# Attention pipeline: the q/k split runs across two steps, with the causal rotation sum and split residuals moved to the vector engine

A Trainium2 kernel in raw Bass, reviewed for correctness before it was run.

## The reference

~~~python
import numpy as np
import jax
import jax.numpy as jnp
def _softmax(x, axis=-1):
    return jax.nn.softmax(x, axis=axis)
def _gelu(x):
    return jax.nn.gelu(x, approximate=True)
def _silu(x):
    return jax.nn.silu(x)
def _sigmoid(x):
    return jax.nn.sigmoid(x)
def _layernorm(x, axis=-1, eps=1e-05):
    m = jnp.mean(x, axis=axis, keepdims=True)
    v = jnp.var(x, axis=axis, keepdims=True)
    return (x - m) / jnp.sqrt(v + eps)
def _scatter_add(tgt, idx, src, axis=0):
    return tgt.at[idx].add(src)
def _segment_sum(src, seg, n):
    return jax.ops.segment_sum(src, seg, n)
kernel_name = 'mk_seq_preln_d2_jaxref_r8_16e28b'
def setup_inputs(seed: int=0):
    np.random.seed(seed)
    _w = jnp.asarray
    def _L0_attn_setup():
        import jax, jax.numpy as jnp
        import numpy as np
        NUM_HEAD = 16
        HIDDEN = 128
        HEAD_DIM = HIDDEN // NUM_HEAD
        key = jax.random.key(seed)
        k1, k2, k3, k4, k5 = jax.random.split(key, 5)
        scale = 0.02
        x = jax.random.normal(k1, (2, 256, HIDDEN), dtype=jnp.float32)
        w_in = jax.random.normal(k2, (3 * HIDDEN, HIDDEN), dtype=jnp.float32) * scale
        b_in = jax.random.normal(k3, (3 * HIDDEN,), dtype=jnp.float32) * scale
        w_out = jax.random.normal(k4, (HIDDEN, HIDDEN), dtype=jnp.float32) * scale
        b_out = jax.random.normal(k5, (HIDDEN,), dtype=jnp.float32) * scale
        return {'x': x, 'w_in': w_in, 'b_in': b_in, 'w_out': w_out, 'b_out': b_out}
    _L0_attn_in = _L0_attn_setup()
    def _L0_ffn_setup():
        import jax, jax.numpy as jnp
        import numpy as np
        E = 8
        D = 128
        DO = 128
        R = 64
        H = 32
        B, T = (8, 256)
        key = jax.random.key(seed)
        ks = jax.random.split(key, 12)
        s = lambda k, shape, fan: jax.random.normal(k, shape, jnp.float32) / np.sqrt(fan)
        return {'x': jax.random.normal(ks[0], (B, T, D), jnp.float32), 'W_base': s(ks[1], (D, DO), D), 'b_base': jnp.zeros((DO,), jnp.float32), 'Wd1': s(ks[2], (E, D, H), D), 'bd1': jnp.zeros((E, H), jnp.float32), 'Wd2': s(ks[3], (E, H, D), H), 'bd2': jnp.zeros((E, D), jnp.float32), 'Wa_down': s(ks[4], (E, D, R), D), 'ba_down': jnp.zeros((E, R), jnp.float32), 'Wa_up': s(ks[5], (E, R, DO), R), 'ba_up': jnp.zeros((E, DO), jnp.float32)}
    _L0_ffn_in = _L0_ffn_setup()
    def _L1_attn_setup():
        import jax, jax.numpy as jnp
        import numpy as np
        N_EMBD = 128
        N_HEAD = 16
        HEAD_DIM = N_EMBD // N_HEAD
        def _rope_tables(T, dim):
            inv_freq = 1.0 / 10000.0 ** (jnp.arange(0, dim, 2, dtype=jnp.float32) / dim)
            t = jnp.arange(T, dtype=jnp.float32)
            freqs = jnp.einsum('i,j->ij', t, inv_freq)
            emb = jnp.concatenate([freqs, freqs], axis=-1)
            return (jnp.cos(emb), jnp.sin(emb))
        def _apply_rope(x, cos, sin):
            x1, x2 = jnp.split(x, 2, axis=-1)
            rotated = jnp.concatenate([-x2, x1], axis=-1)
            return x * cos + rotated * sin
        key = jax.random.key(seed)
        k1, k2, k3 = jax.random.split(key, 3)
        B, T = (4, 256)
        scale = 1.0 / np.sqrt(N_EMBD)
        x = jax.random.normal(k1, (B, T, N_EMBD), dtype=jnp.float32)
        W_attn = jax.random.normal(k2, (N_EMBD, 3 * N_EMBD), dtype=jnp.float32) * scale
        W_proj = jax.random.normal(k3, (N_EMBD, N_EMBD), dtype=jnp.float32) * scale
        return {'x': x, 'W_attn': W_attn, 'W_proj': W_proj}
    _L1_attn_in = _L1_attn_setup()
    def _L1_ffn_setup():
        import jax, jax.numpy as jnp
        import numpy as np
        DIM = 128
        def _reference_tuple_inner(x, W_r, W_k, W_v, mu_r, mu_k):
            B, T, C = x.shape
            x_prev = jnp.concatenate([jnp.zeros((B, 1, C), x.dtype), x[:, :-1, :]], axis=1)
            xr = mu_r * x + (1.0 - mu_r) * x_prev
            xk = mu_k * x + (1.0 - mu_k) * x_prev
            r = jax.nn.sigmoid(jnp.einsum('btc,dc->btd', xr, W_r))
            k = jnp.einsum('btc,dc->btd', xk, W_k)
            k_act = jnp.square(jax.nn.relu(k))
            out = r * jnp.einsum('btc,dc->btd', k_act, W_v)
            new_state = x[:, -1, :]
            return (out, new_state)
        key = jax.random.key(seed)
        ks = jax.random.split(key, 6)
        B, T, C = (8, 256, DIM)
        x = jax.random.normal(ks[0], (B, T, C), dtype=jnp.float32)
        s = 1.0 / np.sqrt(C)
        W_r = jax.random.uniform(ks[1], (C, C), jnp.float32, -s, s)
        W_k = jax.random.uniform(ks[2], (C, C), jnp.float32, -s, s)
        W_v = jax.random.uniform(ks[3], (C, C), jnp.float32, -s, s)
        mu_r = jax.random.uniform(ks[4], (C,), jnp.float32)
        mu_k = jax.random.uniform(ks[5], (C,), jnp.float32)
        return {'x': x, 'W_r': W_r, 'W_k': W_k, 'W_v': W_v, 'mu_r': mu_r, 'mu_k': mu_k}
    _L1_ffn_in = _L1_ffn_setup()
    _d = {'L0_attn_x': _L0_attn_in['x'], 'L0_attn_w_in': _L0_attn_in['w_in'], 'L0_attn_b_in': _L0_attn_in['b_in'], 'L0_attn_w_out': _L0_attn_in['w_out'], 'L0_attn_b_out': _L0_attn_in['b_out'], 'L0_ffn_W_base': _L0_ffn_in['W_base'], 'L0_ffn_b_base': _L0_ffn_in['b_base'], 'L0_ffn_Wd1': _L0_ffn_in['Wd1'], 'L0_ffn_bd1': _L0_ffn_in['bd1'], 'L0_ffn_Wd2': _L0_ffn_in['Wd2'], 'L0_ffn_bd2': _L0_ffn_in['bd2'], 'L0_ffn_Wa_down': _L0_ffn_in['Wa_down'], 'L0_ffn_ba_down': _L0_ffn_in['ba_down'], 'L0_ffn_Wa_up': _L0_ffn_in['Wa_up'], 'L0_ffn_ba_up': _L0_ffn_in['ba_up'], 'L1_attn_W_attn': _L1_attn_in['W_attn'], 'L1_attn_W_proj': _L1_attn_in['W_proj'], 'L1_ffn_W_r': _L1_ffn_in['W_r'], 'L1_ffn_W_k': _L1_ffn_in['W_k'], 'L1_ffn_W_v': _L1_ffn_in['W_v'], 'L1_ffn_mu_r': _L1_ffn_in['mu_r'], 'L1_ffn_mu_k': _L1_ffn_in['mu_k']}
    _x0 = _d['L0_attn_x']
    _d['L0_attn_x'] = jax.random.normal(jax.random.fold_in(jax.random.key(seed), 1), (32, 256, 128), dtype=_x0.dtype)
    del _x0
    return _d
def reference(L0_attn_x, L0_attn_w_in, L0_attn_b_in, L0_attn_w_out, L0_attn_b_out, L0_ffn_W_base, L0_ffn_b_base, L0_ffn_Wd1, L0_ffn_bd1, L0_ffn_Wd2, L0_ffn_bd2, L0_ffn_Wa_down, L0_ffn_ba_down, L0_ffn_Wa_up, L0_ffn_ba_up, L1_attn_W_attn, L1_attn_W_proj, L1_ffn_W_r, L1_ffn_W_k, L1_ffn_W_v, L1_ffn_mu_r, L1_ffn_mu_k):
    def _L0_attn_ref(x, w_in, b_in, w_out, b_out):
        import jax, jax.numpy as jnp
        import numpy as np
        NUM_HEAD = 16
        HIDDEN = 128
        HEAD_DIM = HIDDEN // NUM_HEAD
        B, S, D = x.shape
        qkv = x @ w_in.T + b_in
        q, k, v = jnp.split(qkv, 3, axis=-1)
        def heads(t):
            return t.reshape(B, S, NUM_HEAD, HEAD_DIM).transpose(0, 2, 1, 3)
        q, k, v = (heads(q), heads(k), heads(v))
        scores = jnp.einsum('bhqd,bhkd->bhqk', q, k) / jnp.sqrt(jnp.asarray(HEAD_DIM, dtype=x.dtype))
        attn = jax.nn.softmax(scores, axis=-1)
        out = jnp.einsum('bhqk,bhkd->bhqd', attn, v)
        out = out.transpose(0, 2, 1, 3).reshape(B, S, D)
        return out @ w_out.T + b_out
    def _L0_ffn_ref(x, W_base, b_base, Wd1, bd1, Wd2, bd2, Wa_down, ba_down, Wa_up, ba_up):
        import jax, jax.numpy as jnp
        import numpy as np
        E = 8
        D = 128
        DO = 128
        R = 64
        H = 32
        B, T = (8, 256)
        base = jnp.einsum('btd,do->bto', x, W_base) + b_base
        h = jax.nn.relu(jnp.einsum('btd,edh->ebth', x, Wd1) + bd1[:, None, None, :])
        recon = jnp.einsum('ebth,ehd->ebtd', h, Wd2) + bd2[:, None, None, :]
        losses = jnp.mean((recon - x[None]) ** 2, axis=(2, 3))
        idx = jnp.argmin(losses, axis=0)
        a = jax.nn.relu(jnp.einsum('btd,bdr->btr', x, Wa_down[idx]) + ba_down[idx][:, None, :])
        adapter_out = jnp.einsum('btr,bro->bto', a, Wa_up[idx]) + ba_up[idx][:, None, :]
        return base + adapter_out
    def _L1_attn_ref(x, W_attn, W_proj):
        import jax, jax.numpy as jnp
        import numpy as np
        N_EMBD = 128
        N_HEAD = 16
        HEAD_DIM = N_EMBD // N_HEAD
        def _rope_tables(T, dim):
            inv_freq = 1.0 / 10000.0 ** (jnp.arange(0, dim, 2, dtype=jnp.float32) / dim)
            t = jnp.arange(T, dtype=jnp.float32)
            freqs = jnp.einsum('i,j->ij', t, inv_freq)
            emb = jnp.concatenate([freqs, freqs], axis=-1)
            return (jnp.cos(emb), jnp.sin(emb))
        def _apply_rope(x, cos, sin):
            x1, x2 = jnp.split(x, 2, axis=-1)
            rotated = jnp.concatenate([-x2, x1], axis=-1)
            return x * cos + rotated * sin
        B, T, C = x.shape
        H, D = (N_HEAD, HEAD_DIM)
        qkv = x @ W_attn
        q, k, v = jnp.split(qkv, 3, axis=-1)
        q = q.reshape(B, T, H, D).transpose(0, 2, 1, 3)
        k = k.reshape(B, T, H, D).transpose(0, 2, 1, 3)
        v = v.reshape(B, T, H, D).transpose(0, 2, 1, 3)
        cos, sin = _rope_tables(T, D)
        q = _apply_rope(q, cos, sin)
        k = _apply_rope(k, cos, sin)
        att = jnp.einsum('bhqd,bhkd->bhqk', q, k) * (1.0 / np.sqrt(D))
        causal = jnp.tril(jnp.ones((T, T), dtype=bool))
        att = jnp.where(causal, att, -jnp.inf)
        att = jax.nn.softmax(att, axis=-1)
        y = jnp.einsum('bhqk,bhkd->bhqd', att, v)
        y = y.transpose(0, 2, 1, 3).reshape(B, T, C)
        return y @ W_proj
    def _L1_ffn_ref(x, W_r, W_k, W_v, mu_r, mu_k):
        import jax, jax.numpy as jnp
        import numpy as np
        DIM = 128
        def _reference_tuple_inner(x, W_r, W_k, W_v, mu_r, mu_k):
            B, T, C = x.shape
            x_prev = jnp.concatenate([jnp.zeros((B, 1, C), x.dtype), x[:, :-1, :]], axis=1)
            xr = mu_r * x + (1.0 - mu_r) * x_prev
            xk = mu_k * x + (1.0 - mu_k) * x_prev
            r = jax.nn.sigmoid(jnp.einsum('btc,dc->btd', xr, W_r))
            k = jnp.einsum('btc,dc->btd', xk, W_k)
            k_act = jnp.square(jax.nn.relu(k))
            out = r * jnp.einsum('btc,dc->btd', k_act, W_v)
            new_state = x[:, -1, :]
            return (out, new_state)
        return _reference_tuple_inner(x, W_r, W_k, W_v, mu_r, mu_k)[0]
    x = L0_attn_x
    x = x + _L0_attn_ref(_layernorm(x, axis=-1), L0_attn_w_in, L0_attn_b_in, L0_attn_w_out, L0_attn_b_out)
    x = x + _L0_ffn_ref(_layernorm(x, axis=-1), L0_ffn_W_base, L0_ffn_b_base, L0_ffn_Wd1, L0_ffn_bd1, L0_ffn_Wd2, L0_ffn_bd2, L0_ffn_Wa_down, L0_ffn_ba_down, L0_ffn_Wa_up, L0_ffn_ba_up)
    x = x + _L1_attn_ref(_layernorm(x, axis=-1), L1_attn_W_attn, L1_attn_W_proj)
    x = x + _L1_ffn_ref(_layernorm(x, axis=-1), L1_ffn_W_r, L1_ffn_W_k, L1_ffn_W_v, L1_ffn_mu_r, L1_ffn_mu_k)
    return x
_drawn_inputs = setup_inputs
def setup_inputs(seed=0):
    import zlib
    import numpy as np
    out = dict(_drawn_inputs(seed))
    spreads = {'L0_ffn_b_base': (0.0, 0.1),
     'L0_ffn_bd1': (0.0, 0.1),
     'L0_ffn_bd2': (0.0, 0.1),
     'L0_ffn_ba_down': (0.0, 0.1),
     'L0_ffn_ba_up': (0.0, 0.1)}
    factors = {'L1_ffn_W_r': 4.267, 'L1_ffn_mu_r': 8.0}
    for name, (base, spread) in spreads.items():
        noise = np.random.default_rng([zlib.crc32(name.encode()), seed]).standard_normal(out[name].shape)
        drawn = base * np.exp(spread * noise) if base else spread * noise
        out[name] = jnp.asarray(drawn.astype(out[name].dtype))
    for name, factor in factors.items():
        out[name] = (out[name] * factor).astype(out[name].dtype)
    return out
~~~

## The kernel before

This version passed the check below.

Parts that the change does not touch are left out, as marked.

~~~python
import concourse.bass as bass
from concourse import mybir
from contextlib import ExitStack
F32, BF16, U32 = mybir.dt.float32, mybir.dt.bfloat16, mybir.dt.uint32
ALU, ACT, AX = mybir.AluOpType, mybir.ActivationFunctionType, mybir.AxisListType
NB, T, D = 32, 256, 128
P = 128
NT = T // P
H, HD = 16, 8
NPART = 3
KROWS = NPART * NPART * HD
MROWS = NPART
NBUF = 3
EPS = 1e-5
class Seq:
    def __init__(self, const, turn=None, per_turn=0):
        self.const, self.turn, self.per_turn = const, turn, per_turn
    def __add__(self, k):
        return Seq(self.const + k, self.turn, self.per_turn)
    def __sub__(self, k):
        return self + -k
    def times(self, n, more=0):
        value = self.const * n + more
        return value if self.turn is None else self.turn * (self.per_turn * n) + value
def live(b):
    return b.turn is not None or 0 <= b.const < NB
def begun(b):
    return b.turn is not None or b.const >= 0
def upto(b, per=1, more=None):
    if b.turn is None and b.const >= NB:
        b, more = Seq(NB - 1), None
    return b.times(per, per if more is None else more)
# ... lines 33 to 44 left out
def attention(nc, name, x_sb, x_loaded, w, causal):
    NBUF = 4
    if causal:
        a_chunks = [(0, range(4 * c, 4 * c + 4), P) for c in range(4)]
        a_chunks += [(1, range(2 * c, 2 * c + 2), T) for c in range(8)]
# ... lines 50 to 52 left out
    for region in range(2):
        for ab in range(2):
            for kt in range(NT):
                if causal and kt == 1:
                    b_chunks.append((region, ab, kt, range(4), P))
                else:
                    b_chunks += [(region, ab, kt, range(2), 0), (region, ab, kt, range(2, 4), 0)]
                group_last.append(len(b_chunks) - 1)
    NA, NBC, NG = len(a_chunks), len(b_chunks), len(group_last)
    NP = 6 if causal else 8
    assert NBC % NP == 0 and NA % 2 == 0 and NBC % 2 == 0
    group_of = [next(g for g in range(NG) if group_last[g] >= c) for c in range(NBC)]
    LATE, PV_LATE = 4, 3
    NPOS = NBC + LATE
    at = [group_last[g] + LATE + PV_LATE for g in range(NG)]
    pv_now = [[g for g in range(NG) if at[g] == p] for p in range(NPOS)]
    pv_before = [[g for g in range(NG) if at[g] == NPOS + p] for p in range(NPOS)]
    TRANSPOSE_X, OUT_1, DEN, INVERT, SPREAD, RECIP_T, NORMALISE = 1, 3, 4, 5, 7, 9, 10
    if causal:
        PROJECT_Q, PROJECT_K, ROPE, PROJECT_V, VALUE = 2, 3, (3, 4), 6, 7
        MOVE_QK, ROUND1, REST1, ROUND2, REST2 = 4, 8, 9, 10, 11
        STATS, RSTD, SPLIT_MAX, OUT_PROJECT, UPDATE, CENTRE = 8, 10, 13, 13, 14, 13
    else:
        PROJECT_Q, PROJECT_K, ROPE, PROJECT_V, VALUE = 3, 3, (4, 4), 5, 6
        MOVE_QK, ROUND1, REST1, ROUND2, REST2 = 4, 5, 6, 8, 9
        STATS, RSTD, SPLIT_MAX, OUT_PROJECT, UPDATE, CENTRE = 13, 15, 16, 17, 18, 17
    OUT_0 = at[NG // 2 - 1] + 1
    scratch = nc.dram_tensor(f"{name}_scratch", (NBUF, 3 * NPART - 1, P, T), BF16).ap()
    ctx = ExitStack()
    with ctx:
        def sb(nm, shape, dt=F32):
            return ctx.enter_context(nc.sbuf_tensor(f"{name}_{nm}", shape, dt))
        def sem(nm):
            return ctx.enter_context(nc.semaphore(f"{name}_{nm}"))
        stats = sb("stats", [P, NBUF, NT, 6])
        meanvar = sb("meanvar", [P, NBUF, NT, 2])
        vareps = sb("vareps", [P, NBUF, NT])
        rstd = sb("rstd", [P, NBUF, NT])
        xn = sb("xn", [P, 2, NT, D])
        xnT = sb("xnT", [P, 2, T])
        qk = sb("qk", [P, 2, 2, T])
        roped = sb("roped", [P, 2, 2, T]) if causal else None
        resid = sb("resid", [P, 2, T])
        parts = sb("parts", [P, 2, 2 * NPART, T], BF16)
        qstack = sb("qstack", [P, NBUF, H * T], BF16)
        kstack = sb("kstack", [P, NBUF, H * T], BF16)
        vpad = sb("vpad", [P, NBUF, NT, H * 32])
        negmax = sb("negmax", [P, NBUF, NT, H])
        mresid = sb("mresid", [P, NT, H])
        mparts = sb("mparts", [P, NBUF, NT, NPART, H], BF16)
        maxT = sb("maxT", [NPART * H, NBUF, T], BF16)
        probs = sb("probs", [P, NP, 2 * T])
        outT = sb("outT", [P, 2, 2 * T])
# ... lines 106 to 108 left out
        def bank(nm):
            return ctx.enter_context(nc.psum_tensor(f"{name}_{nm}", [P, 512], F32))
# ... lines 111 to 113 left out
        m0, m1 = bank("m0"), bank("m1")
        maxT_ps = m0[0:NPART * H, 0:T // 2].bitcast(BF16)
        stats_done, meanvar_done, vareps_done, rstd_done, xn_done = map(
            sem, ("stats_done", "meanvar_done", "vareps_done", "rstd_done", "xn_done"))
        xnT_in_m0, xnT_ready = sem("xnT_in_m0"), sem("xnT_ready")
        q_in_m1, k_in_m0, qk_moved, qk_ready = sem("q_in_m1"), sem("k_in_m0"), sem("qk_moved"), sem("qk_ready")
        v_in_psum, v_ready = sem("v_in_psum"), sem("v_ready")
        part_rounded, part_taken, parts_ready, stacks_loaded = map(
            sem, ("part_rounded", "part_taken", "parts_ready", "stacks_loaded"))
        a_scored, a_maxed = sem("a_scored"), sem("a_maxed")
        msplit_step, mparts_ready, maxT_in_m0, maxT_ready, maxrow_loaded = map(
            sem, ("msplit_step", "mparts_ready", "maxT_in_m0", "maxT_ready", "maxrow_loaded"))
        b_scored, exp_done, probs_ready = sem("b_scored"), sem("exp_done"), sem("probs_ready")
        if not causal:
            probs_ready = exp_done
        pv_done, out_moved = sem("pv_done"), sem("out_moved")
# ... lines 130 to 132 left out
        def stack_rows(n, which):
            ap = scratch[n, which * NPART, :, :]
            return bass.AP(ap.tensor, ap.offset,
                           [[which * P * T, NPART], [H * T, NPART * HD], [1, H * T]])
        def strided_pairs(pairs):
            ap = pairs[:, :, 0:HD]
            dims = [list(x) for x in ap.ap]
            return bass.AP(ap.tensor, ap.offset, [dims[0], dims[1], [48, 2], dims[2]])
        parts_stored = sem("parts_stored")
        NSTACK = 2
        apart = sem("apart")
        block = ctx.enter_context(nc.Block())
        @block.sync
        def _(sp):
            def step(s, r):
                b, n = s + 3, (r + 3) % NBUF
                if live(b):
                    sp.wait_ge(parts_ready, upto(b))
                    sp.sem_inc(apart, 1)
                    if begun(b - NBUF):
                        sp.wait_ge(b_scored, upto(b - NBUF, NBC))
                        sp.sem_inc(apart, 1)
                    for slot, first, count in ((0, 0, 2 * NPART), (2 * NPART, NPART, NPART - 1)):
                        sp.dma_start(scratch[n, slot:slot + count, :, :].rearrange("a p t -> p a t"),
                                     parts[:, n % 2, first:first + count, :]).then_inc(parts_stored, 16)
                    sp.wait_ge(parts_stored, b.times(32, 32))
                    sp.sem_inc(apart, 1)
                    if begun(b - 1):
                        sp.wait_ge(stacks_loaded, upto(b - 1, 16 * NSTACK))
                        sp.sem_inc(apart, 1)
                    sp.dma_start(qstack[0:KROWS, n, :], stack_rows(n, 0)).then_inc(stacks_loaded, 16)
# ... lines 164 to 171 left out
            run_steps(sp, step, -3, NB - 2, ahead=4, nbuf=NBUF)
        @block.gpsimd
        def _(pool):
            nc.gpsimd.memset(kstack[64:P, :, :], 1.0).then_inc(consts_set, 1)
            pool.wait_ge(consts_set, 1)
            nc.gpsimd.memset(vpad[:, :, :, :], 0.0).then_inc(consts_set, 1)
            pool.wait_ge(consts_set, 2)
            pairs = vpad[:, :, :, :].rearrange("p n t (g u) -> p (n t) g u", u=64)
            nc.gpsimd.memset(pairs[:, :, :, 8:16], 1.0).then_inc(consts_set, 1)
            nc.gpsimd.memset(pairs[:, :, :, 56:64], 1.0).then_inc(consts_set, 1)
            def mask(b, c):
                region, ab, kt, groups, q0 = b_chunks[c]
                pool.wait_ge(exp_done, upto(b, NBC, c + 1))
                pool.sem_inc(apart, 1)
                n = len(groups)
                tile = probs[:, c % NP, :].rearrange("p (g q) -> p g q", g=n)[:, :, 0:P]
                nc.gpsimd.affine_select(out=tile, in_=tile, compare_op=ALU.is_ge, fill=0.0, base=0,
                                        pattern=[[0, n], [1, P]], channel_multiplier=-1)\
                    .then_inc(probs_ready, 1)
            def rope_sum(s, r, i):
                b, n = s + 3, (r + 3) % NBUF
                if live(b):
                    pool.wait_ge(qk_moved, upto(b, 2, i + 1))
                    nc.gpsimd.tensor_tensor(qk[:, n % 2, i, :], roped[:, i, 0, :], roped[:, i, 1, :], ALU.add)\
                        .then_inc(qk_ready, 1)
            def rest1(s, r):
                b, n = s + 3, (r + 3) % NBUF
                if live(b):
                    pool.wait_ge(part_rounded, upto(b, 2, 1))
                    nc.gpsimd.tensor_tensor(resid[:, :, :], qk[:, n % 2, :, :], parts[:, n % 2, 0::NPART, :],
                                            ALU.subtract).then_inc(part_taken, 1)
            def rest2(s, r):
                b, n = s + 3, (r + 3) % NBUF
                if live(b):
                    pool.wait_ge(part_rounded, upto(b, 2))
                    nc.gpsimd.tensor_tensor(parts[:, n % 2, 2::NPART, :], resid[:, :, :],
                                            parts[:, n % 2, 1::NPART, :], ALU.subtract).then_inc(parts_ready, 1)
            def inverse_spread(s, r):
                b, n = s + 4, r
                if live(b):
                    pool.wait_ge(meanvar_done, upto(b, NT))
                    pool.sem_inc(apart, 1)
                    nc.gpsimd.tensor_scalar(vareps[:, n, :], meanvar[:, n, :, 1], EPS, None, ALU.add).then_inc(vareps_done, 1)
                    pool.wait_ge(vareps_done, b.times(1, 1))
                    pool.sem_inc(apart, 1)
                    nc.gpsimd.tensor_tensor(rstd[:, n, :], vareps[:, n, :], w["neghalf"][:, 0:NT], ALU.pow)\
                        .then_inc(rstd_done, 1)
            def split_max(s, r):
                b, n = s + 1, (r + 1) % NBUF
                if not live(b):
                    return
                pool.wait_ge(a_maxed, upto(b, NA))
                pool.sem_inc(apart, 1)
                m = [mparts[:, n, :, i, :] for i in range(NPART)]
                src = negmax[:, n, :, :]
                nc.gpsimd.tensor_copy(m[0], src).then_inc(msplit_step, 1)
                pool.wait_ge(msplit_step, b.times(3, 1))
                pool.sem_inc(apart, 1)
                nc.gpsimd.tensor_tensor(mresid[:, :, :], src, m[0], ALU.subtract).then_inc(msplit_step, 1)
                pool.wait_ge(msplit_step, b.times(3, 2))
                pool.sem_inc(apart, 1)
                nc.gpsimd.tensor_copy(m[1], mresid[:, :, :]).then_inc(msplit_step, 1)
                pool.wait_ge(msplit_step, b.times(3, 3))
                pool.sem_inc(apart, 1)
                nc.gpsimd.tensor_tensor(m[2], mresid[:, :, :], m[1], ALU.subtract).then_inc(mparts_ready, 1)
            def step(s, r):
                for p in range(NPOS):
                    if causal and p >= LATE and live(s):
                        mask(s, p - LATE)
                    for i in range(2):
                        if causal and p == ROPE[i] + 1:
                            rope_sum(s, r, i)
                    if p == REST1:
                        rest1(s, r)
                    if p == REST2:
                        rest2(s, r)
                    if p == RSTD:
                        inverse_spread(s, r)
                    if p == SPLIT_MAX:
                        split_max(s, r)
            run_steps(pool, step, -4, NB, ahead=4, nbuf=NBUF)
        @block.scalar
        def _(act):
            def move_out(b, n, region):
                if live(b):
                    act.wait_ge(pv_done, upto(b, NG, (region + 1) * NG // 2))
                    nc.scalar.activation(outT[:, n % 2, region * T:(region + 1) * T], bank_o[region][:, 0:T],
                                         ACT.Copy).then_inc(out_moved, 1)
            def exponential(s, r, c):
                if live(s):
                    act.wait_ge(b_scored, upto(s, NBC, c + 1))
                    if c >= NP:
                        act.wait_ge(pv_done, upto(s, NG, group_of[c - NP] + 1))
                    else:
                        if begun(s - 1):
# ... lines 267 to 269 left out
            def step(s, r):
                b, n = s + 3, (r + 3) % NBUF
                for p in range(NPOS):
                    if p == TRANSPOSE_X and live(b):
                        act.wait_ge(xnT_in_m0, upto(b))
                        nc.scalar.activation(xnT[:, n % 2, :], m0[:, 0:T], ACT.Copy).then_inc(xnT_ready, 1)
                    if p == OUT_1:
                        move_out(s - 1, (r - 1) % NBUF, 1)
                    if p >= LATE:
                        exponential(s, r, p - LATE)
                    if p == MOVE_QK and live(b) and not causal:
                        act.wait_ge(q_in_m1, upto(b))
                        nc.scalar.activation(qk[:, n % 2, 0, :], m1[:, 0:T], ACT.Identity,
                                             bias=w["bq_scaled"][:, :], scale=float(HD) ** -0.5).then_inc(qk_ready, 1)
                        nc.scalar.activation(qk[:, n % 2, 1, :], m1[:, T:2 * T], ACT.Identity, bias=w["bk"][:, :])\
                            .then_inc(qk_ready, 1)
                    if p == VALUE and live(b) and causal:
                        act.wait_ge(v_in_psum, upto(b))
                        for t in range(NT):
                            dst = strided_pairs(vpad[:, n, t, :].rearrange("p (g u) -> p g u", u=64))
                            src = m0[:, t * P:(t + 1) * P].rearrange("p (g a d) -> p g a d", a=2, d=HD)
                            nc.scalar.activation(dst, src, ACT.Copy).then_inc(v_ready, 1)
                    if p == ROUND1 and live(b):
                        act.wait_ge(qk_ready, upto(b, 2))
                        if begun(b - 2):
                            act.wait_ge(parts_stored, upto(b - 2, 32))
                        nc.scalar.activation(parts[:, n % 2, 0::NPART, :], qk[:, n % 2, :, :], ACT.Copy)\
                            .then_inc(part_rounded, 1)
                    if p == ROUND2 and live(b):
                        act.wait_ge(part_taken, upto(b))
                        nc.scalar.activation(parts[:, n % 2, 1::NPART, :], resid[:, :, :], ACT.Copy)\
                            .then_inc(part_rounded, 1)
                    if p == SPREAD and live(s - 1):
                        act.wait_ge(recip_done, upto(s - 1))
                        if begun(s - 2):
                            act.wait_ge(recip_in_o1, upto(s - 2))
                        ap = recip[:, (r - 1) % 2, :]
                        each16 = bass.AP(ap.tensor, ap.offset, [*[list(x) for x in ap.ap], [0, 16]])
                        nc.scalar.activation(recip16[:, :, :].rearrange("p a (h c) -> p (a h) c", c=16), each16,
                                             ACT.Copy).then_inc(recip_spread, 1)
                    if p == OUT_0:
                        move_out(s, r, 0)
                b, n = s + 1, (r + 1) % NBUF
                if live(b):
                    act.wait_ge(maxT_in_m0, upto(b))
                    nc.scalar.activation(maxT[:, n, :], maxT_ps, ACT.Copy).then_inc(maxT_ready, 1)
            run_steps(act, step, -3, NB, ahead=4, nbuf=NBUF)
        @block.vector
        def _(dve):
# ... lines 319 to 336 left out
            def centre(s, r):
                b, n = s + 4, r
                if live(b):
                    dve.wait_ge(rstd_done, upto(b))
                    if begun(b - 2):
                        dve.wait_ge(xnT_in_m0, upto(b - 2))
                    for t in range(NT):
                        nc.vector.tensor_scalar(xn[:, n % 2, t, :], x_sb[:, bass.ds(b.times(T, t * P), P)],
                                                meanvar[:, n, t, 0:1], rstd[:, n, t:t + 1],
                                                ALU.subtract, ALU.mult).then_inc(xn_done, 1)
            def rope(s, r, i):
                b = s + 3
                if live(b) and causal:
                    dve.wait_ge((q_in_m1, k_in_m0)[i], upto(b))
                    if begun(b - 1):
                        dve.wait_ge(qk_ready, upto(b - 1, 2))
                    nc.vector.tensor_tensor(roped[:, i, :, :], (m1, m0)[i][:, :].rearrange("p (a t) -> p a t", a=2),
                                            w["rope"][:, i, :, :], ALU.mult).then_inc(qk_moved, 1)
            def value(s, r):
                b, n = s + 3, (r + 3) % NBUF
                if live(b) and not causal:
                    dve.wait_ge(v_in_psum, upto(b))
                    for t in range(NT):
                        dst = strided_pairs(vpad[:, n, t, :].rearrange("p (g u) -> p g u", u=64))
                        src = m0[:, t * P:(t + 1) * P].rearrange("p (g a d) -> p g a d", a=2, d=HD)
                        bias = w["bv"][:, :].rearrange("p (g a d) -> p g a d", a=2, d=HD)
                        nc.vector.tensor_tensor(dst, src, bias, ALU.add).then_inc(v_ready, 1)
            def invert(s, r):
                b, n = s - 1, (r - 1) % NBUF
                if live(b):
                    dve.wait_ge(den_in_o1, upto(b))
                    nc.vector.reciprocal(recip[:, n % 2, :], bank_o[1][:, 0:NT * H]).then_inc(recip_done, 1)
            def normalise(s, r):
                b, n = s - 1, (r - 1) % NBUF
# ... lines 371 to 373 left out
            def update(s, r):
                b = s - 1
                if live(b):
                    dve.wait_ge(y_in_psum, upto(b))
                    tile = x_sb[:, bass.ds(b.times(T), T)]
                    nc.vector.tensor_tensor(tile, m1[:, 0:T], tile, ALU.add).then_inc(x_updated, 1)
            def step(s, r):
                for p in range(NPOS):
                    for i in range(2):
                        if causal and p == ROPE[i]:
                            rope(s, r, i)
                    if p == INVERT:
                        invert(s, r)
                    if p < NA:
                        maxima(s + 1, (r + 1) % NBUF, p)
                    if p == VALUE:
                        value(s, r)
                    if p == NORMALISE:
                        normalise(s, r)
                    if p == UPDATE:
                        update(s, r)
                    if p == STATS:
                        spread(s, r)
                    if p == CENTRE:
                        centre(s, r)
            dve.wait_ge(consts_set, 4)
            if x_loaded is not None:
                dve.wait_ge(x_loaded, 32)
            run_steps(dve, step, -4, NB, ahead=4, nbuf=NBUF)
        @block.tensor
        def _(pe):
            def score_a(b, n, c):
                if not live(b):
                    return
                if c == 0:
# ... lines 409 to 415 left out
                ps = bank_a[c % 2]
                if causal:
                    masked = ps[:, :].rearrange("p (h k) -> p h k", k=keys)[:, :, keys - P:keys]
                    nc.tensor.matmul(masked, w["ident_bf"][:, :], w["mask"][:, 0:len(heads), :],
                                     start=True, stop=False, skip_group_check=True)
                for i, h in enumerate(heads):
                    last = nc.tensor.matmul(
                        ps[:, i * keys:(i + 1) * keys],
                        qstack[0:KROWS, n, h * T + qt * P:h * T + qt * P + P],
                        kstack[0:KROWS, n, h * T:h * T + keys],
                        start=not causal, stop=True, skip_group_check=causal)
                last.then_inc(a_scored, 1)
            def score_b(b, n, c):
                if not live(b):
                    return
                if c == 0:
# ... lines 432 to 446 left out
            def weigh(b, n, g):
                if not live(b):
                    return
                if g == 0:
                    pe.wait_ge(v_ready, upto(b, NT))
                region, ab, kt, groups, q0 = b_chunks[group_last[g]]
                if g % (NG // 2) == 0:
                    if begun(b - 1):
                        pe.wait_ge(out_moved, upto(b - 1, 2, region + 1))
                    if region == 1 and begun(b - 1):
                        pe.wait_ge(normed, upto(b - 1))
                pe.wait_ge(probs_ready, upto(b, NBC, group_last[g] + 1))
                nq = T - q0
                for j in range(4):
                    h = region * 8 + j * 2 + ab
                    c = next(c for c in range(NBC) if b_chunks[c][:3] == (region, ab, kt) and j in b_chunks[c][3])
                    i = j - b_chunks[c][3][0]
                    last = nc.tensor.matmul(
# ... lines 465 to 480 left out
            def project_q(s, r):
                b, n = s + 3, (r + 3) % NBUF
                if live(b):
# ... lines 484 to 486 left out
                    nc.tensor.matmul(m1[:, 0:T], w["wq"][:, :], xnT[:, n % 2, :], start=True, stop=True)
                    nc.tensor.matmul(m1[:, T:2 * T], w["wqrot" if causal else "wk"][:, :], xnT[:, n % 2, :],
                                     start=True, stop=True).then_inc(q_in_m1, 1)
            def project_k(s, r):
                b, n = s + 3, (r + 3) % NBUF
                if live(b) and causal:
                    nc.tensor.matmul(m0[:, 0:T], w["wk"][:, :], xnT[:, n % 2, :], start=True, stop=True)
                    nc.tensor.matmul(m0[:, T:2 * T], w["wkrot"][:, :], xnT[:, n % 2, :],
                                     start=True, stop=True).then_inc(k_in_m0, 1)
            def project_v(s, r):
                b, n = s + 3, (r + 3) % NBUF
                if live(b):
                    if causal:
                        pe.wait_ge(qk_moved, upto(b, 2))
                    for t in range(NT):
                        last = nc.tensor.matmul(m0[:, t * P:(t + 1) * P], xnT[:, n % 2, t * P:(t + 1) * P],
# ... lines 503 to 524 left out
            def project_out(s, r):
                b, n = s - 1, (r - 1) % NBUF
                if live(b):
                    pe.wait_ge(normed, upto(b))
                    pe.wait_ge(qk_moved if causal else qk_ready, upto(s + 3, 2))
                    for t in range(NT):
                        for region in range(2):
# ... lines 532 to 547 left out
            def step(s, r):
                for p in range(NPOS):
                    if p == TRANSPOSE_X:
                        transpose_x(s, r)
                    if p == PROJECT_Q:
                        project_q(s, r)
                    if p == PROJECT_K:
                        project_k(s, r)
                    if p == PROJECT_V:
                        project_v(s, r)
                    if p == DEN:
                        pick_den(s, r)
                    if p == RECIP_T:
                        spread_recip(s, r)
                    if p == OUT_PROJECT:
# ... lines 563 to 574 left out
def expert_ffn(nc, x_sb, w, wa_down, ba_down, wa_up, ba_up):
    NBF = 5
    E, HE, R = 8, 32, 64
    XC, OC, H1C, HXW = P, 2 * P, 2 * P + 1, 3 * P + 1
    MC = 2 * P + 1
    ctx = ExitStack()
    with ctx:
        def sb(nm, shape, dt=F32):
            return ctx.enter_context(nc.sbuf_tensor(f"f0_{nm}", shape, dt))
        def sem(nm):
            return ctx.enter_context(nc.semaphore(f"f0_{nm}"))
# ... lines 586 to 602 left out
        def bank(nm):
            return ctx.enter_context(nc.psum_tensor(f"f0_{nm}", [P, 512], F32))
# ... lines 605 to 617 left out
        NCONST = 2
# ... lines 619 to 622 left out
        def _(sp):
# ... lines 624 to 626 left out
            def step(s, n):
                if not live(s):
                    return
                sp.wait_ge(expert_known, upto(s))
# ... lines 631 to 639 left out
            steps(sp, step, 0, NB - 1)
        @block.gpsimd
        def _(pool):
            nc.gpsimd.memset(hx[:, :, :, OC:OC + 1], 1.0).then_inc(consts_set, 1)
            pool.wait_ge(consts_set, 1)
            nc.gpsimd.memset(hidT[R:R + 2, :, :], 1.0).then_inc(consts_set, 1)
            def step(s, n):
                b, n = s + 2, (n + 2) % NBF
                if live(b):
                    pool.wait_ge(meanvar_done, upto(b, NT))
                    pool.sem_inc(apart, 1)
                    nc.gpsimd.tensor_scalar(vareps[:, n, :], meanvar[:, n, :, 1], EPS, None, ALU.add)\
                        .then_inc(vareps_done, 1)
                    pool.wait_ge(vareps_done, upto(b))
                    nc.gpsimd.tensor_tensor(rstd[:, n, :], vareps[:, n, :], w["neghalf"][:, 0:NT], ALU.pow)\
                        .then_inc(rstd_done, 1)
            steps(pool, step, -2, NB - 3)
        @block.scalar
        def _(act):
            def step(s, r):
                b, n = s + 1, (r + 1) % NBF
                if live(b):
                    act.wait_ge(xnT_in_psum, upto(b))
                    nc.scalar.activation(xnT[:, n, :], ps_x[:, 0:T], ACT.Copy, accum_out=xsum[:, n:n + 1])\
                        .then_inc(xnT_ready, 1)
                b, n = s - 2, (r - 2) % NBF
# ... lines 666 to 683 left out
        def _(dve):
# ... lines 685 to 694 left out
            def centre(s, r):
                b, n = s + 2, (r + 2) % NBF
                if live(b):
# ... lines 698 to 700 left out
                    for t in range(NT):
                        nc.vector.tensor_scalar(hx[:, n, t, XC:XC + D], x_sb[:, bass.ds(b.times(T, t * P), P)],
                                                meanvar[:, n, t, 0:1], rstd[:, n, t:t + 1],
                                                ALU.subtract, ALU.mult).then_inc(xn_done, 1)
            def step(s, r):
                if live(s):
                    dve.wait_ge(moments_in_psum, upto(s, 2))
                    for g in range(2):
                        nc.vector.tensor_tensor_reduce(
                            out=weighed[:, r, g, :], in0=ps_g[g][:, 0:MC], in1=w["moment_weights"][:, g, :],
                            scale=1.0, scalar=0.0, op0=ALU.mult, op1=ALU.add,
                            accum_out=rowloss[:, r, g:g + 1]).then_inc(moments_weighed, 1)
                norm(s, r)
                b, n = s + 1, (r + 1) % NBF
                if live(b):
                    dve.wait_ge(h_in_psum, upto(b))
                    nc.vector.tensor_tensor(hpre[:, n, :, :], ps_h[:, :].rearrange("p (t h) -> p t h", t=NT),
                                            w["bd1"][:, :, :], ALU.add).then_inc(h_biased, 1)
                centre(s, r)
                if live(s):
# ... lines 721 to 730 left out
                if live(b):
                    dve.wait_ge(y_in_psum, upto(b))
                    tile = x_sb[:, bass.ds(b.times(T), T)]
                    nc.vector.tensor_tensor(tile, ps_y[:, 0:T], tile, ALU.add).then_inc(x_updated, 1)
            dve.wait_ge(consts_set, NCONST)
            steps(dve, step, -2, NB + 1)
# ... lines 737 to 796 left out
def channel_mix(nc, x_sb, w, out):
    ctx = ExitStack()
    with ctx:
        def sb(nm, shape, dt=F32):
            return ctx.enter_context(nc.sbuf_tensor(f"f1_{nm}", shape, dt))
        def sem(nm):
            return ctx.enter_context(nc.semaphore(f"f1_{nm}"))
        def bank(nm):
            return ctx.enter_context(nc.psum_tensor(f"f1_{nm}", [P, 512], F32))
# ... lines 806 to 832 left out
        def _(sp):
# ... lines 834 to 841 left out
            sp.wait_ge(stored, 16 * NB)
        @block.gpsimd
        def _(pool):
            nc.gpsimd.memset(xnT[:, :, 0:1], 0.0).then_inc(consts_set, 1)
            def step(s, r):
                b, n = s + 1, (r + 1) % NBUF
                if live(b):
                    pool.wait_ge(xnT_ready, upto(b))
                    nc.gpsimd.tensor_tensor(delta[:, n, :], xnT[:, n, 1:1 + T], xnT[:, n, 0:T], ALU.subtract)\
                        .then_inc(delta_ready, 1)
                b, n = s + 2, (r + 2) % NBUF
                if live(b):
                    pool.wait_ge(meanvar_done, upto(b, NT))
                    pool.sem_inc(apart, 1)
                    nc.gpsimd.tensor_scalar(vareps[:, n, :], meanvar[:, n, :, 1], EPS, None, ALU.add)\
                        .then_inc(vareps_done, 1)
                    pool.wait_ge(vareps_done, upto(b))
                    nc.gpsimd.tensor_tensor(rstd[:, n, :], vareps[:, n, :], w["neghalf"][:, 0:NT], ALU.pow)\
                        .then_inc(rstd_done, 1)
            steps(pool, step, -2, NB)
        @block.scalar
        def _(act):
            def step(s, r):
                b, n = s + 1, (r + 1) % NBUF
                if live(b):
                    act.wait_ge(xnT_in_psum, upto(b))
                    nc.scalar.activation(xnT[:, n, 1:1 + T], ps_x[:, 0:T], ACT.Copy).then_inc(xnT_ready, 1)
                if live(s):
                    act.wait_ge(k_in_psum, upto(s))
# ... lines 871 to 879 left out
        def _(dve):
            def step(s, r):
# ... lines 882 to 891 left out
                if live(b):
                    dve.wait_ge(v_in_psum, upto(b))
                    nc.vector.scalar_tensor_tensor(out=gated[:, n, :], in0=tanh_r[:, n, :], scalar=1.0,
                                                   in1=ps_v[:, 0:T], op0=ALU.add, op1=ALU.mult)\
                        .then_inc(gated_ready, 1)
                b, n = s + 1, (r + 1) % NBUF
                if live(b):
                    dve.wait_ge(delta_ready, upto(b))
                    for i, mu in enumerate(("mu_r", "mu_k")):
                        nc.vector.scalar_tensor_tensor(out=mixed[:, n, i, :], in0=delta[:, n, :],
                                                       scalar=w[mu][:, :], in1=xnT[:, n, 0:T],
                                                       op0=ALU.mult, op1=ALU.add).then_inc(mixed_ready, 1)
                b, n = s + 2, (r + 2) % NBUF
                if live(b):
                    dve.wait_ge(rstd_done, upto(b))
                    for t in range(NT):
                        nc.vector.tensor_scalar(xn[:, n, t, :], x_sb[:, bass.ds(b.times(T, t * P), P)],
                                                meanvar[:, n, t, 0:1], rstd[:, n, t:t + 1],
                                                ALU.subtract, ALU.mult).then_inc(xn_done, 1)
                b, n = s - 1, (r - 1) % NBUF
                if live(b):
                    dve.wait_ge(gated_ready, upto(b))
                    tile = x_sb[:, bass.ds(b.times(T), T)]
                    nc.vector.scalar_tensor_tensor(out=tile, in0=gated[:, n, :], scalar=0.5, in1=tile,
                                                   op0=ALU.mult, op1=ALU.add).then_inc(result_ready, 1)
            steps(dve, step, -2, NB)
        @block.tensor
# ... lines 919 to 951 left out
def transformer_kernel(nc, a, out):
    E, HE = 8, 32
    ctx = ExitStack()
    with ctx:
        def sb(nm, shape, dt=F32):
            return ctx.enter_context(nc.sbuf_tensor(nm, shape, dt))
        x_sb = sb("x_sb", [P, NB * NT * D])
        x_loaded = ctx.enter_context(nc.semaphore("x_loaded"))
# ... lines 960 to 976 left out
        with inner:
            bd2T_sq = inner.enter_context(nc.sbuf_tensor("bd2T_sq", [P, E], F32))
            w2b2 = inner.enter_context(nc.sbuf_tensor("w2b2", [P, 2, E], F32))
            w2b2_sum = inner.enter_context(nc.sbuf_tensor("w2b2_sum", [P, 2], F32))
            ps = [inner.enter_context(nc.psum_tensor(f"setup{i}", [P, 512], F32)) for i in range(4)]
            loaded, squared, products, tables = (inner.enter_context(nc.semaphore(nm)) for nm in
# ... lines 983 to 1007 left out
            def _(dve):
# ... lines 1009 to 1019 left out
                for g in range(2):
# ... lines 1021 to 1026 left out
                    dve.wait_ge(tables, 2 * g + 1)
                    nc.vector.tensor_reduce(out=w2b2_sum[:, g:g + 1], in_=w2b2[:, g, :], axis=AX.X, op=ALU.add)\
                        .then_inc(tables, 1)
                    dve.wait_ge(tables, 2 * g + 2)
# ... lines 1031 to 1043 left out
        attention(nc, "a0", x_sb, x_loaded,
                  shared | {nm[3:]: w[nm] for nm in w if nm.startswith("l0_")}, causal=False)
        expert_ffn(nc, x_sb, w, a["wa_down"], a["ba_down"], a["wa_up"], a["ba_up"])
        attention(nc, "a1", x_sb, None, shared | {nm[3:]: w[nm] for nm in w if nm.startswith("l1_")}, causal=True)
        channel_mix(nc, x_sb, w, out)
def kernel(**inputs):
# ... lines 1050 to 1053 left out
    E, HE = 8, 32
# ... lines 1055 to 1101 left out
    for name, v in arr.items():
        v = np.ascontiguousarray(v)
        arrays[f"in_{name}_dram"] = v
        aps[name] = nc.dram_tensor(f"in_{name}_dram", v.shape, mybir.dt.from_np(v.dtype), kind="ExternalInput").ap()
    out = nc.dram_tensor("out_0_dram", (NB * T, D), F32, kind="ExternalOutput").ap()
# ... lines 1107 to 1110 left out
~~~

## The change

The three-way bf16 split of q and k is spread over two pipeline steps. The first rounding and residual stay in the step that projects the batch, and the second rounding, last residual and stack transfers move to the next step at `ROUND2, REST2 = 2, 3`. For the causal layer the rotary sum becomes one vector instruction covering q and k, and both residuals move to the vector engine, so GpSimd keeps only the masks, the inverse spread and the maximum split. The maximum split is issued ahead of the mask at its position and `SPREAD` moves one position earlier, to shorten waits on the critical path.

~~~diff
--- before.py
+++ after.py
@@ -66,16 +66,17 @@
     NPOS = NBC + LATE
     at = [group_last[g] + LATE + PV_LATE for g in range(NG)]
     pv_now = [[g for g in range(NG) if at[g] == p] for p in range(NPOS)]
     pv_before = [[g for g in range(NG) if at[g] == NPOS + p] for p in range(NPOS)]
-    TRANSPOSE_X, OUT_1, DEN, INVERT, SPREAD, RECIP_T, NORMALISE = 1, 3, 4, 5, 7, 9, 10
+    TRANSPOSE_X, OUT_1, DEN, INVERT, SPREAD, RECIP_T, NORMALISE = 1, 3, 4, 5, 6, 9, 10
+    ROUND2, REST2 = 2, 3
     if causal:
-        PROJECT_Q, PROJECT_K, ROPE, PROJECT_V, VALUE = 2, 3, (3, 4), 6, 7
-        MOVE_QK, ROUND1, REST1, ROUND2, REST2 = 4, 8, 9, 10, 11
+        PROJECT_Q, PROJECT_K, ROPE, ROPE_SUM, PROJECT_V, VALUE = 2, 3, (3, 4), 5, 6, 7
+        MOVE_QK, ROUND1, REST1 = 4, 10, 12
         STATS, RSTD, SPLIT_MAX, OUT_PROJECT, UPDATE, CENTRE = 8, 10, 13, 13, 14, 13
     else:
-        PROJECT_Q, PROJECT_K, ROPE, PROJECT_V, VALUE = 3, 3, (4, 4), 5, 6
-        MOVE_QK, ROUND1, REST1, ROUND2, REST2 = 4, 5, 6, 8, 9
+        PROJECT_Q, PROJECT_K, ROPE, ROPE_SUM, PROJECT_V, VALUE = 3, 3, (4, 4), 5, 5, 6
+        MOVE_QK, ROUND1, REST1 = 4, 12, 13
         STATS, RSTD, SPLIT_MAX, OUT_PROJECT, UPDATE, CENTRE = 13, 15, 16, 17, 18, 17
     OUT_0 = at[NG // 2 - 1] + 1
     scratch = nc.dram_tensor(f"{name}_scratch", (NBUF, 3 * NPART - 1, P, T), BF16).ap()
     ctx = ExitStack()
@@ -144,9 +145,9 @@
         block = ctx.enter_context(nc.Block())
         @block.sync
         def _(sp):
             def step(s, r):
-                b, n = s + 3, (r + 3) % NBUF
+                b, n = s + 2, (r + 2) % NBUF
                 if live(b):
                     sp.wait_ge(parts_ready, upto(b))
                     sp.sem_inc(apart, 1)
                     if begun(b - NBUF):
@@ -187,22 +188,16 @@
                 tile = probs[:, c % NP, :].rearrange("p (g q) -> p g q", g=n)[:, :, 0:P]
                 nc.gpsimd.affine_select(out=tile, in_=tile, compare_op=ALU.is_ge, fill=0.0, base=0,
                                         pattern=[[0, n], [1, P]], channel_multiplier=-1)\
                     .then_inc(probs_ready, 1)
-            def rope_sum(s, r, i):
-                b, n = s + 3, (r + 3) % NBUF
-                if live(b):
-                    pool.wait_ge(qk_moved, upto(b, 2, i + 1))
-                    nc.gpsimd.tensor_tensor(qk[:, n % 2, i, :], roped[:, i, 0, :], roped[:, i, 1, :], ALU.add)\
-                        .then_inc(qk_ready, 1)
             def rest1(s, r):
                 b, n = s + 3, (r + 3) % NBUF
                 if live(b):
                     pool.wait_ge(part_rounded, upto(b, 2, 1))
                     nc.gpsimd.tensor_tensor(resid[:, :, :], qk[:, n % 2, :, :], parts[:, n % 2, 0::NPART, :],
                                             ALU.subtract).then_inc(part_taken, 1)
             def rest2(s, r):
-                b, n = s + 3, (r + 3) % NBUF
+                b, n = s + 2, (r + 2) % NBUF
                 if live(b):
                     pool.wait_ge(part_rounded, upto(b, 2))
                     nc.gpsimd.tensor_tensor(parts[:, n % 2, 2::NPART, :], resid[:, :, :],
                                             parts[:, n % 2, 1::NPART, :], ALU.subtract).then_inc(parts_ready, 1)
@@ -235,21 +230,18 @@
                 pool.sem_inc(apart, 1)
                 nc.gpsimd.tensor_tensor(m[2], mresid[:, :, :], m[1], ALU.subtract).then_inc(mparts_ready, 1)
             def step(s, r):
                 for p in range(NPOS):
+                    if p == SPLIT_MAX:
+                        split_max(s, r)
                     if causal and p >= LATE and live(s):
                         mask(s, p - LATE)
-                    for i in range(2):
-                        if causal and p == ROPE[i] + 1:
-                            rope_sum(s, r, i)
-                    if p == REST1:
+                    if p == REST1 and not causal:
                         rest1(s, r)
-                    if p == REST2:
+                    if p == REST2 and not causal:
                         rest2(s, r)
                     if p == RSTD:
                         inverse_spread(s, r)
-                    if p == SPLIT_MAX:
-                        split_max(s, r)
             run_steps(pool, step, -4, NB, ahead=4, nbuf=NBUF)
         @block.scalar
         def _(act):
             def move_out(b, n, region):
@@ -294,11 +286,11 @@
                         if begun(b - 2):
                             act.wait_ge(parts_stored, upto(b - 2, 32))
                         nc.scalar.activation(parts[:, n % 2, 0::NPART, :], qk[:, n % 2, :, :], ACT.Copy)\
                             .then_inc(part_rounded, 1)
-                    if p == ROUND2 and live(b):
-                        act.wait_ge(part_taken, upto(b))
-                        nc.scalar.activation(parts[:, n % 2, 1::NPART, :], resid[:, :, :], ACT.Copy)\
+                    if p == ROUND2 and live(s + 2):
+                        act.wait_ge(part_taken, upto(s + 2))
+                        nc.scalar.activation(parts[:, (r + 2) % 2, 1::NPART, :], resid[:, :, :], ACT.Copy)\
                             .then_inc(part_rounded, 1)
                     if p == SPREAD and live(s - 1):
                         act.wait_ge(recip_done, upto(s - 1))
                         if begun(s - 2):
@@ -351,8 +343,26 @@
                     if begun(b - 1):
                         dve.wait_ge(qk_ready, upto(b - 1, 2))
                     nc.vector.tensor_tensor(roped[:, i, :, :], (m1, m0)[i][:, :].rearrange("p (a t) -> p a t", a=2),
                                             w["rope"][:, i, :, :], ALU.mult).then_inc(qk_moved, 1)
+            def rope_sum(s, r):
+                b, n = s + 3, (r + 3) % NBUF
+                if live(b) and causal:
+                    dve.wait_ge(qk_moved, upto(b, 2))
+                    nc.vector.tensor_tensor(qk[:, n % 2, :, :], roped[:, :, 0, :], roped[:, :, 1, :], ALU.add)\
+                        .then_inc(qk_ready, 2)
+            def rest1(s, r):
+                b, n = s + 3, (r + 3) % NBUF
+                if live(b):
+                    dve.wait_ge(part_rounded, upto(b, 2, 1))
+                    nc.vector.tensor_tensor(resid[:, :, :], qk[:, n % 2, :, :], parts[:, n % 2, 0::NPART, :],
+                                            ALU.subtract).then_inc(part_taken, 1)
+            def rest2(s, r):
+                b, n = s + 2, (r + 2) % NBUF
+                if live(b):
+                    dve.wait_ge(part_rounded, upto(b, 2))
+                    nc.vector.tensor_tensor(parts[:, n % 2, 2::NPART, :], resid[:, :, :],
+                                            parts[:, n % 2, 1::NPART, :], ALU.subtract).then_inc(parts_ready, 1)
             def value(s, r):
                 b, n = s + 3, (r + 3) % NBUF
                 if live(b) and not causal:
                     dve.wait_ge(v_in_psum, upto(b))
@@ -389,8 +399,14 @@
                     if p == VALUE:
                         value(s, r)
                     if p == NORMALISE:
                         normalise(s, r)
+                    if p == ROPE_SUM:
+                        rope_sum(s, r)
+                    if p == REST1 and causal:
+                        rest1(s, r)
+                    if p == REST2 and causal:
+                        rest2(s, r)
                     if p == UPDATE:
                         update(s, r)
                     if p == STATS:
                         spread(s, r)
~~~

## The check

The check is the build for the chip, then a run in the instruction-level simulator with its race detector on. The run must end, and the outputs must be finite and agree with the reference within bounds. The ways it can end:

A. it passes
B. a data race: two accesses to the same memory (SBUF, PSUM or DRAM) that nothing orders, a PSUM bank conflict among them
C. a semaphore race: a wait that different increments can meet, or an increment or clear that is not ordered with a wait and can change what the wait sees
D. deadlock or hang: instructions wait on each other for ever, whether the build finds the cycle, the simulator stops, or the run times out
E. NaN or inf turns up in an output or on the way
F. wrong values: finite, but they differ from the reference by more than the check allows
G. a read of memory that was never written or still holds another tile's data, or an access out of bounds
H. the build refuses the kernel: no space, an operand or instruction that the hardware rules do not allow, or a check of the builder such as low-precision accumulation
I. the chip stops the program with an error

## The review, before the run

**Batch arithmetic.** Batch b gets `ROUND1` and `rest1` in step b-3, and `ROUND2`, `rest2` and the sync transfers in step b-2. ACT indexes `parts[:, (r + 2) % 2, ...]`, which equals n%2 for NBUF = 4. Batch 31 needs step 29, and sync runs to NB-2 = 30. At s = -3, b = -1 is not live. `score_a(0)` comes at s = -1, after the stacks of batch 0 load in step -2.

**`part_rounded`.** Only ACT increments it. `ROUND2(b)` at p=2 precedes `ROUND1(b+1)` at p=10 or 12 of the same step. The values are therefore 2b+1, 2b+2, 2b+3, which match `upto(b, 2, 1)` and `upto(b, 2)`.

**`qk_ready`.** The causal layer now adds 2 in one instruction, `.then_inc(qk_ready, 2)`. All visible waits use whole batches, `upto(b, 2)`, so the count is right. An increment of 2 on a compute instruction is unusual here; the Trainium skill's overview gives compute increments as 1. A builder objection is possible but unlikely.

**`resid` (one buffer, now live across a step boundary).**
- `rest1(b+1)` waits for `ROUND1(b+1)`, which ACT issues after `ROUND2(b)`, so ACT's read is finished.
- `rest2(b)`'s read of `resid` must also precede `rest1(b+1)`'s write on the same engine.
- In the causal layer, DVE's self-wait on `qk_moved` at p=6 covers a rope issued after `rest2`.
- In the non-causal layer, GpSimd issues nothing between `rest2` at p=3 and `rest1` at p=13. The inverse spread's self-wait used to fall between them. Only program order is left.
- Both instructions cover the same 128 partitions. By the skill's GPSIMD page each core finishes its own share before starting the next instruction, so the write cannot overtake the read. This is the place to trust least if the detector demands a semaphore for a same-engine write after read.

**`parts`.** `ROUND1(b)` waits for `parts_stored` of b-2, which sync stores in step b-4. The later writes of b follow from that. Sync waits for its own 32 per batch, so the stores of two batches never mix.

**`qk` and `roped`.** `rope_sum` waits for both `qk_moved` increments. The next `rope` waits for `qk_ready` of b-1. `rest1` reads `qk` after `ROUND1`, which waited for `qk_ready`. Overwriting `qk` two batches later is safe. In the causal layer DVE's self-wait on `qk_moved` in `rope_sum` covers `rest1(b-2)`; in the other, ACT has already waited for `part_taken`.

**Stacks and scratch.** The load for b=s+2 waits for `b_scored` of s-2, the last user of that slot. Earlier loads are awaited before scratch is reused. `score_a(s+1)` at PE p=0 needs the sync transfer of step s-1, which needs `rest2` at p=3 of step s-1.

**Deadlock, causal (16 positions).**
- DVE p=3 waits for ACT p=2, which waits for DVE p=12 of the previous step.
- DVE p=12 waits for ACT p=10, which needs DVE p=5, the previous sync step and PE up to p=10. PE there needs earlier maxima.
- ACT `SPREAD` at p=6 needs DVE p=5, which needs PE p=4, which needs ACT p=3.
- `split_max` at p=13 needs DVE p=11. That does not need mask 9 or later, because the PV groups up to p=12 use masks 0 to 5.

**Deadlock, non-causal (20 positions).** GpSimd p=3 needs ACT p=2, and p=13 needs ACT p=12. ACT p=2 needs GpSimd p=13 of the previous step. There is no cycle.

**Shapes and numerics.** `qk[:, n % 2, :, :]`, `roped[:, :, 0, :]` and `parts[:, n % 2, 0::NPART, :]` are all [128, 2, 256] from partition 0. Arithmetic and output dtypes match the GpSimd version. `roped` is None in the non-causal layer, but `rope_sum` is guarded by `causal`. No new PSUM access appears.

Chances: A 75%, B 12%, C 3%, D 4%, E 0.5%, F 2%, G 1%, H 2%, I 0.5%.

Forecast: A

## The result

The version failed with a data race.

~~~text
RaceCondition: Single-core race (core 0)
WRITE(a0_resid) without proper synchronization with prior op READ(a0_resid) which is Pool instruction #15, but this WRITE is only synchronized with Pool instructions through #14.
Prior Instruction I-379 :  PL TensorTensor wait:S[a0_part_rounded]>=2 out=[dt.bfloat16@a0_parts_set+512:[[3072, 128], [768, 2], [1, 256]]] in=[dt.float32@a0_resid_set:[[512, 128], [1, 512]], dt.bfloat16@a0_parts_set+256:[[3072, 128], [768, 2], [1, 256]]] op=AluOpType.subtract  update:S[a0_parts_ready]++1
Current Instruction I-381 :  PL TensorTensor wait:S[a0_part_rounded]>=3 out=[dt.float32@a0_resid_set:[[512, 128], [1, 512]]] in=[dt.float32@a0_qk_set+512:[[1024, 128], [1, 512]], dt.bfloat16@a0_parts_set+1536:[[3072, 128], [768, 2], [1, 256]]] op=AluOpType.subtract  update:S[a0_part_taken]++1
~~~

## The repair

A later version passed the same check. Against the failing version:

~~~diff
--- before.py
+++ after.py
@@ -186,18 +186,20 @@
                 pool.sem_inc(apart, 1)
                 n = len(groups)
                 tile = probs[:, c % NP, :].rearrange("p (g q) -> p g q", g=n)[:, :, 0:P]
                 nc.gpsimd.affine_select(out=tile, in_=tile, compare_op=ALU.is_ge, fill=0.0, base=0,
                                         pattern=[[0, n], [1, P]], channel_multiplier=-1)\
                     .then_inc(probs_ready, 1)
             def rest1(s, r):
                 b, n = s + 3, (r + 3) % NBUF
                 if live(b):
+                    if begun(b - 1):
+                        pool.wait_ge(parts_ready, upto(b - 1))
                     pool.wait_ge(part_rounded, upto(b, 2, 1))
                     nc.gpsimd.tensor_tensor(resid[:, :, :], qk[:, n % 2, :, :], parts[:, n % 2, 0::NPART, :],
                                             ALU.subtract).then_inc(part_taken, 1)
             def rest2(s, r):
                 b, n = s + 2, (r + 2) % NBUF
                 if live(b):
                     pool.wait_ge(part_rounded, upto(b, 2))
                     nc.gpsimd.tensor_tensor(parts[:, n % 2, 2::NPART, :], resid[:, :, :],
                                             parts[:, n % 2, 1::NPART, :], ALU.subtract).then_inc(parts_ready, 1)
@@ -347,18 +349,20 @@
             def rope_sum(s, r):
                 b, n = s + 3, (r + 3) % NBUF
                 if live(b) and causal:
                     dve.wait_ge(qk_moved, upto(b, 2))
                     nc.vector.tensor_tensor(qk[:, n % 2, :, :], roped[:, :, 0, :], roped[:, :, 1, :], ALU.add)\
                         .then_inc(qk_ready, 2)
             def rest1(s, r):
                 b, n = s + 3, (r + 3) % NBUF
                 if live(b):
+                    if begun(b - 1):
+                        dve.wait_ge(parts_ready, upto(b - 1))
                     dve.wait_ge(part_rounded, upto(b, 2, 1))
                     nc.vector.tensor_tensor(resid[:, :, :], qk[:, n % 2, :, :], parts[:, n % 2, 0::NPART, :],
                                             ALU.subtract).then_inc(part_taken, 1)
             def rest2(s, r):
                 b, n = s + 2, (r + 2) % NBUF
                 if live(b):
                     dve.wait_ge(part_rounded, upto(b, 2))
                     nc.vector.tensor_tensor(parts[:, n % 2, 2::NPART, :], resid[:, :, :],
                                             parts[:, n % 2, 1::NPART, :], ALU.subtract).then_inc(parts_ready, 1)
~~~

## Which parts matter

Each of these was run through the same check:

- only the part of the repair at lines 195 to 195 (from `pool.wait_ge(part_rounded, upto(b, 2, 1))`) of the failing version: passed the check
- only the part of the repair at lines 356 to 356 (from `dve.wait_ge(part_rounded, upto(b, 2, 1))`) of the failing version: failed with a data race, as before

## Why

**The fault.** `resid` is a single buffer, used as `resid[:, :, :]` with no batch index. In the non-causal layer (`a0`), GpSimd writes it in `rest1` and reads it again in `rest2`. The change put `rest2` of batch b and `rest1` of batch b+1 into the same step, at `REST2` = 3 and `REST1` = 13, with no GpSimd instruction between them. `inverse_spread` is at `RSTD` = 15 and `split_max` at `SPLIT_MAX` = 16, both later.

**The message, counted out.** In step s = -2, `rest2` handles b = 0 and waits `upto(b, 2)` = 2 on `part_rounded`. That is I-379. `rest1` handles b = 1 and waits `upto(b, 2, 1)` = 3. That is I-381. The offsets agree: I-379 writes `parts` at +512, the third slot of half 0. I-381 reads `qk` at +512 and `parts` at +1536, which are half 1.

The third increment of `part_rounded` comes from ACT's `ROUND1` of batch 1. It proves that ACT's `ROUND2` of batch 0 came earlier, so `rest1` of batch 0 had finished and ACT had finished reading `resid`. ROUND1 also depends, through `qk`, on `rstd` of batch 1, which GpSimd computed at p = 15 of step -3. That is the last GpSimd work before `rest2` of batch 0, which fits "only synchronized with Pool instructions through #14". Nothing ROUND1 depends on includes `rest2` of batch 0 itself, instruction #15. Its only signal is `parts_ready`, for which, in the printed code, only sync waits. So no semaphore orders the new write of `resid` after the earlier read.

**Why the earlier version passed.** There, in the non-causal layer, `rest2` of batch b ran at p = 9 and `inverse_spread` followed at p = 15, before the next step's `rest1`. The line `pool.wait_ge(vareps_done, b.times(1, 1))` waits on a GpSimd instruction issued after `rest2`. The detector's "through #14" wording suggests that such a wait covers all earlier GpSimd instructions. Moving `rest2` into the next step took that cover away.

**The repair.** The line `pool.wait_ge(parts_ready, upto(b - 1))`, placed before the write, removes the fault. `upto(b - 1)` equals b, and `parts_ready` reaches b exactly when `rest2` of batch b-1 completes, since only `rest2` increments it. The guard `begun(b - 1)` skips batch 0. The wait names the very read that must finish, so it orders the pair; it does not merely hide it. It cannot block for ever on its own, because that `rest2` stands earlier in the same GpSimd program and does not depend on this `rest1`.

With only this part the check passed. With only the vector-engine part it failed as before. The `dve.wait_ge(parts_ready, upto(b - 1))` line is therefore not needed for this check. In the causal layer DVE issues `rest2` at p = 3, the second `rope` at p = 4, and `rope_sum` at p = 5 with `dve.wait_ge(qk_moved, upto(b, 2))`. That is a self-wait on an instruction after `rest2`, ahead of `rest1` at p = 12.

**Not settled.** The tool reports one pair. In the non-causal layer the printed code has the same gap for every later pair of batches, but no report shows one. The exact identity of Pool instruction #14 is inferred from the dependency chain.

## On a chip

Probably only the checker objects: by the Trainium skill's "GPSIMD Engine Reference", a core starts the next instruction when it finishes its own share of the last. `rest2` and `rest1` both cover `resid` on the same 128 partitions, so each core should have read its part before overwriting it. That page measures a cross-core read-after-write and does not clear this write-after-read, and nothing here was run on a chip.

## The review in hindsight

The review found the exact place. It said that in the non-causal layer "Only program order is left", called it "the place to trust least", then forecast A and gave B 12%.

The step that went wrong is resting the forecast on "so the write cannot overtake the read". That answered a question about the chip, while the check runs a race detector, and the review judged it likely that program order on GpSimd would satisfy that detector, though it named the doubt.

The kernel itself argued against this. The review cited "The next `rope` waits for `qk_ready` of b-1". After the change that is a vector instruction waiting for an earlier vector instruction's read of `roped` before overwriting it, the same kind of pair that `resid` lacked a wait for. In the earlier version's non-causal layer, too, a self-wait stood between `rest2` and the following `rest1`, as the review noted. Losing the semaphore cover of a single buffer was strong evidence for B.

The causal half was right apart from the position: the self-wait on `qk_moved` covers it, at p = 5 and not at the p = 6 the review gave. The runs of parts agree, since the check passed without the vector-engine wait.

## What to carry to other kernels

When a stage moves to another step of a pipeline, list every single-buffered scratch tile it touches and find the wait that orders the last read of one batch before the first write of the next, also when both are on one engine. A pair may have been covered only by an unrelated self-wait that happened to sit between them, and moving the stage can remove that cover. Under this race detector, program order on GpSimd did not order a read before a later write; the write needed a wait that covers the read, and the repair used the reader's own semaphore.
